# A change to a kernel

A Trainium2 kernel in raw Bass. Each change is traced through the code before it is run; then its result is given, and at the end why.

## The inputs

From the reference program:

~~~python
kernel_name = 'mk_hybrid_d1_jaxref_r8_67dea5'
~~~

The reference program's inputs, by name, type and shape:

~~~text
L0_attn_a_x: float32 [8, 512, 128]
L0_attn_a_Wi: float32 [128, 512]
L0_attn_a_bi: float32 [512]
L0_attn_a_Wx: float32 [256, 384]
L0_attn_a_bx: float32 [384]
L0_attn_a_Wdt: float32 [64, 256]
L0_attn_a_bdt: float32 [256]
L0_attn_a_A_log: float32 [256, 64]
L0_attn_a_Dp: float32 [256]
L0_attn_a_Wo: float32 [256, 128]
L0_attn_a_bo: float32 [128]
L0_attn_a_gamma: float32 [128]
L0_attn_a_beta: float32 [128]
L0_attn_b_Lambda_re: float32 [64]
L0_attn_b_Lambda_im: float32 [64]
L0_attn_b_B: float32 [64, 128, 2]
L0_attn_b_C: float32 [128, 64, 2]
L0_attn_b_D: float32 [128]
L0_attn_b_log_step: float32 [64, 1]
L0_ffn_Wg: float32 [128, 8]
L0_ffn_W1: float32 [8, 128, 256]
L0_ffn_W2: float32 [8, 128, 256]
L0_ffn_W3: float32 [8, 256, 128]
~~~

## The kernel

This version passes the check below.

~~~python
from contextlib import ExitStack
import concourse.bass as bass
from concourse import mybir
ALU = mybir.AluOpType
ACT = mybir.ActivationFunctionType
F32 = mybir.dt.float32
BF16 = mybir.dt.bfloat16
I32 = mybir.dt.int32
AX_X = mybir.AxisListType.X
NB, L, D = 8, 512, 128
DI, NS = 256, 64
E, HID = 8, 256
TT = L // 128
PAIRS = DI // 2
HALF = PAIRS // 2
QUADS, PER_QUAD = 4, 16
EPS = 1e-5
LOWEST = -1e30
D_RING, U_RING, UB_RING, W_RING, H_RING = 2, 1, 3, 3, 8
SUM_AT = 6
U_LEAD = 2
Y_LAG = 3
ADD_LAG = 1
PI = 3.141592653589793
MOE_AT = {1: 17, 2: 84}
QUARTER_SLOTS = {1: 9, 2: 9}
def tile_at(m, j):
    return QUARTER_SLOTS[m] * j // 4
def output_at(m, e):
    return tile_at(m, 2 * e + 1) + 1 + Y_LAG
S5_AT = MOE_AT[1] + output_at(1, E - 1) + ADD_LAG + 1
PRE_AT = 56
LN_AT = [PRE_AT - 6, 7, 11, S5_AT, MOE_AT[2] - 7]
ROUTE = 17
LOADS = 38
PE_STEPS = [
    (5, "post", "Y", "z"), (16, "post", "Y", "x1T"), (MOE_AT[1], "post", "Y", "lg1"),
    (S5_AT + 5, "post", "Y", "uT"), (S5_AT + 8, "post", "H", "P1"), (S5_AT + 8, "post", "G", "P2"),
    (S5_AT + 15, "post", "H", "s5"), (S5_AT + 18, "post", "Y", "s5t"),
    (MOE_AT[2] - 2, "post", "Y", "x3T"), (MOE_AT[2], "post", "Y", "lg2"),
] + [(PRE_AT + _n, "pre", _b, _name) for _n, _b, _name in (
    (0, "H", "xnT"), (2, "G", "in0"), (3, "X", "in1"), (4, "H", "in2"), (5, "G", "in3"), (9, "X", "draw"),
    (10, "H", "Bp"), (11, "G", "C0"), (12, "X", "C1"), (16, "G", "dt0"), (17, "X", "dt1"))]
for _m, _s in MOE_AT.items():
    PE_STEPS += [(_s + tile_at(_m, _j), "post", "HGX"[2 * _j % 3], f"h{_m}_{_j}") for _j in range(2 * E)]
    PE_STEPS += [(_s + tile_at(_m, _j) + 1, "post", "HGX"[(2 * _j + 1) % 3], f"g{_m}_{_j}") for _j in range(2 * E)]
    PE_STEPS += [(_s + output_at(_m, _e), "post", "Y", f"y{_m}_{_e}") for _e in range(E)]
PE_STEPS.sort(key=lambda s: (s[0], s[1] != "post"))
SLOT = {name: slot for slot, _, _, name in PE_STEPS}
BANK = {name: bank for _, _, bank, name in PE_STEPS}
def last_user(k, ring):
    return k - ring if k >= ring else max(j for j in range(PAIRS) if j % ring == k % ring) - PAIRS
def moe_pe(m):
    return sorted([(MOE_AT[m], "lg", 0)] + [(MOE_AT[m] + tile_at(m, j), "h", j) for j in range(2 * E)]
                  + [(MOE_AT[m] + tile_at(m, j) + 1, "g", j) for j in range(2 * E)]
                  + [(MOE_AT[m] + output_at(m, e), "y", e) for e in range(E)], key=lambda s: s[0])
def moe_v(m):
    return sorted([(MOE_AT[m] + tile_at(m, j) + 1, "h", j) for j in range(2 * E)]
                  + [(MOE_AT[m] + tile_at(m, j) + 2, "g", j) for j in range(2 * E)]
                  + [(MOE_AT[m] + output_at(m, e) + 1 + ADD_LAG, "y", e) for e in range(E)], key=lambda s: s[0])
class Turn:
    def __init__(self, b, pre, post, pres, posts):
        self.b, self.pre, self.post, self.pres, self.posts = b, pre, post, pres, posts
    def before(self, name):
        bank = BANK[name]
        steps = [s for s in PE_STEPS if s[2] == bank]
        per = {kind: sum(s[1] == kind for s in steps) for kind in ("pre", "post")}
        here = [s[3] for s in steps if (s[1] == "pre" and self.pre) or (s[1] == "post" and self.post)]
        return 1 + self.pres * per["pre"] + self.posts * per["post"] + here.index(name)
def both(one, other):
    left = [[next(g), g] for g in (one, other)]
    while left:
        first = min(left, key=lambda n: n[0])
        yield first[0]
        first[0] = next(first[1], None)
        left = [n for n in left if n[0] is not None]
def known(n, below):
    return isinstance(n, int) and n < below
def weave(pair, tasks):
    todo = [[t, next(t, None)] for t in tasks]
    for slot in range(PAIRS if pair else 0):
        pair(slot)
        for t in todo:
            while t[1] is not None and t[1] <= slot:
                t[1] = next(t[0], None)
    while any(t[1] is not None for t in todo):
        t = min((t for t in todo if t[1] is not None), key=lambda t: t[1])
        t[1] = next(t[0], None)
def hybrid_kernel(nc, x, Wi, bi, Wx, bx, Wdt, bdt, A_log, Dp, Wo, bo, gamma, beta, Lre, Lim, SB, SC, SD, log_step,
                  Wg, W1, W2, W3, c_ident, c_sel, c_wsum, c_rev, out):
    with ExitStack() as ctx:
        def sb(name, shape, dt=F32):
            return ctx.enter_context(nc.sbuf_tensor(name, shape, dt))
        def sem(name):
            return ctx.enter_context(nc.semaphore(name))
        wi = sb("wi", [128, 2 * DI]); wx = sb("wx", [128, 2, 2 * NS + DI]); wxb = sb("wxb", [128, 2, 128])
        wdt = sb("wdt", [NS, DI]); wo = sb("wo", [128, 2, D]); wg = sb("wg", [128, E])
        w1 = sb("w1", [128, E, HID]); w2 = sb("w2", [128, E, HID]); w3 = sb("w3", [128, E, 2, D])
        ident = sb("ident", [128, 128])
        sel = sb("sel", [96, PER_QUAD, 128], BF16)
        wsum = sb("wsum", [128, PER_QUAD, 32])
        rev = sb("rev", [128, E])
        hbi = sb("hbi", [128, 4]); bxd = sb("bxd", [NS, 1]); bxb = sb("bxb", [128, 1]); bxc = sb("bxc", [128, 2])
        bdts = sb("bdts", [128, 2]); dps_ = sb("dps_", [128, 2]); rows = sb("rows", [1, 3, D]); bcs = sb("bcs", [128, 3, D])
        ones1 = sb("ones1", [1, 128]); one_col = sb("one_col", [128, 1]); mhalf = sb("mhalf", [128, TT])
        al = sb("al", [128, 128]); nega = sb("nega", [128, 128])
        s5p = sb("s5p", [128, 3]); s5w = sb("s5w", [128, 32]); s5i = sb("s5i", [128, 1], I32)
        sbt = sb("sbt", [NS, D, 2]); sct = sb("sct", [128, NS, 2]); bb = sb("bb", [NS, 4, D])
        cc = sb("cc", [128, 2, 2, NS]); mb = sb("mb", [128, 2, 128]); mc = sb("mc", [128, 2, 128])
        cosT = sb("cosT", [128, L]); sinT = sb("sinT", [128, L]); rT = sb("rT", [128, L]); sdt = sb("sdt", [128, 1])
        xnew = sb("xnew", [128, TT, D]); xn = sb("xn", [128, TT, D]); xnT = sb("xnT", [128, L])
        th = sb("th", [128, 2, L]); vh = sb("vh", [128, 2, L]); xs = sb("xs", [128, 2, L]); sres = sb("sres", [128, 2, L])
        draw = sb("draw", [NS, L]); btmp = sb("btmp", [128, L]); cm = sb("cm", [128, 2, L])
        spa = sb("spa", [128, 2, L]); du = sb("du", [128, 2, 2, L])
        rest = sb("rest", [128, L]); parts = sb("parts", [128, 2, 3, 2, L], BF16)
        pdu = sb("pdu", [96, 2, 8, L], BF16); bdup = sb("bdup", [128, L])
        cg = sb("cg", [128, 2, L]); xd = sb("xd", [128, 2, L]); resa = sb("resa", [128, TT, D]); resb = sb("resb", [128, TT, D])
        ub = sb("ub", [128, UB_RING, L]); w = sb("w", [128, W_RING, L]); h = sb("h", [128, H_RING, L])
        yt = sb("yt", [128, L]); y3 = sb("y3", [128, 2, L])
        z = sb("z", [128, TT, D]); x1 = sb("x1", [128, TT, D]); nrm = sb("nrm", [128, TT, D]); nT = sb("nT", [128, L])
        bst = sb("bst", [128, 5, TT, 6]); bag = sb("bag", [128, 5, TT, 2]); var = sb("var", [128, 5, TT]); rs = sb("rs", [128, 5, TT])
        lg = sb("lg", [128, TT, E]); rt = sb("rt", [128, 8, TT, E]); rc = sb("rc", [128, 8, TT])
        tq = sb("tq", [128, 2, L]); sq = sb("sq", [128, 2, L]); aq = sb("aq", [128, 4, L])
        yT = sb("yT", [128, L])
        zt = [tq[:, 0, :], tq[:, 1, :], sq[:, 0, :], sq[:, 1, :]]
        banks = {n: ctx.enter_context(nc.psum_tensor("bank" + n, [128, 512], F32)) for n in "HGXY"}
        dtp = [ctx.enter_context(nc.psum_tensor(f"dtp{j}", [128, 512], F32)) for j in range(D_RING)]
        up = [ctx.enter_context(nc.psum_tensor(f"up{j}", [128, 512], F32)) for j in range(U_RING)]
        ys = ctx.enter_context(nc.psum_tensor("ys", [128, 512], F32))
        filled = {n: sem("filled" + n) for n in "HGXY"}
        drained = {n: sem("drained" + n) for n in "HGXY"}
        loads = sem("loads"); x_in = sem("x_in"); x_out = sem("x_out")
        ones_ready = sem("ones_ready"); angles_ready = sem("angles_ready"); matrices_ready = sem("matrices_ready")
        setup_done = sem("setup_done"); setup_chain = sem("setup_chain"); rows_spread = sem("rows_spread")
        matrices_turned = sem("matrices_turned"); setup_a = sem("setup_a")
        parts_in = [sem("parts_in0"), sem("parts_in1")]; ready = sem("ready")
        d_bc = sem("d_bc"); u_bc = sem("u_bc"); u_copied = sem("u_copied"); da = sem("da"); wq = sem("wq")
        scanned = sem("scanned"); summed = sem("summed"); ys_taken = sem("ys_taken")
        b_ready = sem("b_ready"); gate_ready = sem("gate_ready"); res_ready = sem("res_ready")
        st_s = [sem(f"st_s{k}") for k in range(5)]; ag_s = [sem(f"ag_s{k}") for k in range(5)]; var_s = [sem(f"var_s{k}") for k in range(5)]
        rs_s = [sem(f"rs_s{k}") for k in range(5)]; nrm_s = [sem(f"nrm_s{k}") for k in range(5)]
        th_s = sem("th_s"); silu_s = sem("silu_s"); abs_s = sem("abs_s"); e_s = sem("e_s"); ln_s = sem("ln_s")
        relu_s = sem("relu_s"); du_s = sem("du_s"); hi_s = sem("hi_s"); mid_s = sem("mid_s"); rest_s = sem("rest_s"); lo_s = sem("lo_s")
        yt_s = sem("yt_s"); y3_s = sem("y3_s"); z_s = sem("z_s"); zg_s = sem("zg_s"); x1_s = sem("x1_s")
        gap_s = sem("gap_s"); gap_e = sem("gap_e"); route = sem("route")
        tanh_s = sem("tanh_s"); added = sem("added")
        zt_s = sem("zt_s"); zb_s = sem("zb_s"); zs_s = sem("zs_s"); q1_s = sem("q1_s"); q2_s = sem("q2_s")
        s5_s = sem("s5_s"); x2_s = sem("x2_s"); x3_s = sem("x3_s"); x4_s = sem("x4_s")
        block = ctx.enter_context(nc.Block())
        def turns(eng, pre_a, scan, post):
            weave(None, [pre_a(Turn(-1, True, False, 0, 0))])
            scan(Turn(0, True, False, 1, 0))
            with eng.Fori(1, NB - 1) as b:
                scan(Turn(b, True, True, b + 1, b - 1))
            scan(Turn(NB - 1, False, True, NB, NB - 2))
            weave(None, [post(Turn(NB, False, True, NB, NB - 1))])
        def tasks_of(t, pre_a, post, extra=()):
            return ([post(t)] if t.post else []) + ([pre_a(t)] if t.pre else []) + list(extra)
        @block.sync
        def _(sp):
            sp.sem_inc(x_out, 16)
            loaded = []
            def load(dst, src):
                loaded.append(sp.dma_start(dst, src).then_inc(loads, 16))
            def load_columns(dst, src, at, n):
                for m in range(n):
                    load(dst[:, m:m + 1], src[at + 128 * m:at + 128 * (m + 1)].rearrange("(p a) -> p a", a=1))
            load(ident[:, :], c_ident)
            load(wi[:, :], Wi)
            load_columns(hbi, bi, 0, 4)
            sp.dma_start(xnew[:, :, :], x[0].rearrange("(a p) c -> p a c", p=128)).then_inc(x_in, 16)
            load(wx[:, :, :], Wx.rearrange("(k p) n -> p k n", p=128))
            load(wdt[:, :], Wdt)
            load(bxd[:, :], bx[0:NS].rearrange("(p a) -> p a", a=1))
            for j in range(2):
                load(bxb[64 * j:64 * j + 64, :], bx[NS:2 * NS].rearrange("(p a) -> p a", a=1))
            load_columns(bxc, bx, 2 * NS, 2)
            load_columns(bdts, bdt, 0, 2)
            load_columns(dps_, Dp, 0, 2)
            load(al[:, :], A_log.rearrange("(d j) n -> d (j n)", j=2))
            load(sel[:, :, :], c_sel.rearrange("k (i m) -> k i m", m=128))
            load(wsum[:, :, :], c_wsum.rearrange("k (i m) -> k i m", m=32))
            for n, v in enumerate((bo, gamma, beta)):
                load(rows[:, n, :], v.rearrange("(a n) -> a n", a=1))
            for j in range(2):
                for n, v in enumerate((Lre.rearrange("(p a) -> p a", a=1), Lim.rearrange("(p a) -> p a", a=1), log_step)):
                    load(s5p[64 * j:64 * j + 64, n:n + 1], v)
            load(sbt[:, :, :], SB)
            load(sct[:, :, :], SC)
            load(sdt[:, :], SD.rearrange("(p a) -> p a", a=1))
            load(wo[:, :, :], Wo.rearrange("(k p) n -> p k n", p=128))
            load(wg[:, :], Wg)
            load(rev[:, :], c_rev)
            load(w1[:, :, :], W1.rearrange("e c h -> c e h"))
            load(w2[:, :, :], W2.rearrange("e c h -> c e h"))
            load(w3[:, :, :, :], W3.rearrange("e (k p) c -> p e k c", p=128))
            assert len(loaded) == LOADS
            def send_parts(i, half):
                sp.wait_ge(lo_s, 4 * i + 2 * half + 2)
                for s in range(2):
                    for part in range(3):
                        for q in range(QUADS):
                            sp.dma_start(pdu[32 * part:32 * part + 32, s, 4 * half + q, :],
                                         parts[32 * q:32 * q + 32, s, part, half, :]).then_inc(parts_in[half], 16)
            def pre_a(t):
                i = t.b + 1
                if not known(t.b, 0):
                    sp.wait_ge(res_ready, 2 * i)
                    sp.dma_start(xnew[:, :, :], x[i].rearrange("(a p) c -> p a c", p=128)).then_inc(x_in, 16)
                    sp.wait_ge(u_bc, PAIRS * t.b + HALF)
                    sp.wait_ge(d_bc, PAIRS * t.b + HALF)
                send_parts(i, 0)
            def scan(t):
                if not known(t.b, 1):
                    sp.wait_ge(u_bc, PAIRS * t.b)
                    sp.wait_ge(d_bc, PAIRS * t.b)
                send_parts(t.b, 1)
                if t.pre:
                    pre_a(t)
                if t.post:
                    post(t)
            def post(t):
                c = t.b - 1
                sp.wait_ge(x4_s, c + 1)
                sp.dma_start(out[c].rearrange("(a p) c -> p a c", p=128), x1[:, :, :]).then_inc(x_out, 16)
            pre_a(Turn(-1, True, False, 0, 0))
            scan(Turn(0, True, False, 1, 0))
            with sp.Fori(1, NB - 1) as b:
                scan(Turn(b, True, True, b + 1, b - 1))
            scan(Turn(NB - 1, False, True, NB, NB - 2))
            post(Turn(NB, False, True, NB, NB - 1))
            sp.wait_ge(x_out, 16 * NB + 16)
        @block.tensor
        def _(pe):
            def claim(t, name):
                pe.wait_ge(drained[BANK[name]], t.before(name))
                return banks[BANK[name]]
            def is_filled(t, name, ins):
                ins.then_inc(filled[BANK[name]], 1)
            def turn_tiles(t, name, src):
                p = claim(t, name)
                for a in range(TT):
                    ins = nc.tensor.transpose(p[:, a * 128:(a + 1) * 128], src(a), ident[:, :])
                is_filled(t, name, ins)
            for n in "HGXY":
                pe.sem_inc(filled[n], 1)
            pe.wait_ge(loads, 16 * LOADS)
            pe.wait_ge(setup_a, 1)
            nc.tensor.transpose(up[0][:, 0:128], al[:, :], ident[:, :])
            pe.wait_ge(ones_ready, 1)
            nc.tensor.matmul(dtp[0][:, 0:3 * D], ones1[:, :], rows[:, :, :].rearrange("a n c -> a (n c)"),
                             start=True, stop=True).then_inc(rows_spread, 1)
            pe.wait_ge(matrices_ready, 1)
            for j in range(4):
                nc.tensor.transpose(dtp[1][:, j * 64:(j + 1) * 64], bb[:, j, :], ident[0:64, 0:64])
            for j in range(2):
                ins = nc.tensor.transpose(ys[:, j * 128:(j + 1) * 128], cc[:, j, :, :].rearrange("h c p -> h (c p)"), ident[:, :])
            ins.then_inc(matrices_turned, 1)
            pe.wait_ge(setup_done, 1)
            def pre_a(t):
                i = t.b + 1
                yield SLOT["xnT"]
                pe.wait_ge(nrm_s[0], 4 * i + 4)
                turn_tiles(t, "xnT", lambda a: xn[:, a, :])
                for m in range(4):
                    yield SLOT[f"in{m}"]
                    p = claim(t, f"in{m}")
                    if m == 0:
                        pe.wait_ge(drained[BANK["xnT"]], t.before("xnT") + 1)
                    is_filled(t, f"in{m}", nc.tensor.matmul(p[:, :], wi[:, m * 128:(m + 1) * 128], xnT[:, :],
                                                            start=True, stop=True))
                for name, lhs in (("draw", lambda k: wx[:, k, 0:NS]), ("Bp", lambda k: wxb[:, k, :]),
                                  ("C0", lambda k: wx[:, k, 2 * NS:2 * NS + 128]),
                                  ("C1", lambda k: wx[:, k, 2 * NS + 128:2 * NS + 256])):
                    yield SLOT[name]
                    p = claim(t, name)
                    if name == "draw":
                        pe.wait_ge(silu_s, 4 * i + 2)
                    o = p[0:NS, :] if name == "draw" else p[:, :]
                    for k in range(2):
                        ins = nc.tensor.matmul(o, lhs(k), xs[:, k, :], start=(k == 0), stop=(k == 1))
                    is_filled(t, name, ins)
                for m in range(2):
                    yield SLOT[f"dt{m}"]
                    p = claim(t, f"dt{m}")
                    if m == 0:
                        pe.wait_ge(drained[BANK["draw"]], t.before("draw") + 1)
                    is_filled(t, f"dt{m}", nc.tensor.matmul(p[:, :], wdt[:, m * 128:(m + 1) * 128], draw[:, :],
                                                            start=True, stop=True))
            def moe(t, m):
                c = t.b - 1
                lnk = {1: 2, 2: 4}[m]
                yield SLOT[f"x{2 * m - 1}T"]
                pe.wait_ge(nrm_s[lnk], 4 * c + 4)
                turn_tiles(t, f"x{2 * m - 1}T", lambda a: nrm[:, a, :])
                for slot, name, n in moe_pe(m):
                    yield slot
                    if name == "lg":
                        p = claim(t, f"lg{m}")
                        for a in range(TT):
                            ins = nc.tensor.matmul(p[:, a * E:(a + 1) * E], nT[:, a * 128:(a + 1) * 128], wg[:, :],
                                                   start=True, stop=True)
                        is_filled(t, f"lg{m}", ins)
                    elif name in "hg":
                        p, wt = claim(t, f"{name}{m}_{n}"), w1 if name == "h" else w2
                        is_filled(t, f"{name}{m}_{n}", nc.tensor.matmul(p[:, :], wt[:, n // 2, n % 2 * 128:n % 2 * 128 + 128],
                                                                        nT[:, :], start=True, stop=True))
                    else:
                        p = claim(t, f"y{m}_{n}")
                        for k in range(2):
                            pe.wait_ge(drained[BANK[f"g{m}_{2 * n + k}"]], t.before(f"g{m}_{2 * n + k}") + 1)
                        for a in range(TT):
                            for k in range(2):
                                ins = nc.tensor.matmul(p[:, a * 128:(a + 1) * 128], aq[:, (2 * n + k) % 4, a * 128:(a + 1) * 128],
                                                       w3[:, n, k, :], start=(k == 0), stop=(k == 1))
                        is_filled(t, f"y{m}_{n}", ins)
            def post(t):
                c = t.b - 1
                yield SLOT["z"]
                p = claim(t, "z")
                pe.wait_ge(y3_s, 2 * c + 2)
                for a in range(TT):
                    for k in range(2):
                        ins = nc.tensor.matmul(p[:, a * 128:(a + 1) * 128], y3[:, k, a * 128:(a + 1) * 128], wo[:, k, :],
                                               start=(k == 0), stop=(k == 1))
                is_filled(t, "z", ins)
                yield from moe(t, 1)
                yield SLOT["uT"]
                pe.wait_ge(nrm_s[3], 4 * c + 4)
                turn_tiles(t, "uT", lambda a: nrm[:, a, :])
                yield SLOT["P1"]
                for k, name in enumerate(("P1", "P2")):
                    p = claim(t, name)
                    if k == 0:
                        pe.wait_ge(drained[BANK["uT"]], t.before("uT") + 1)
                    is_filled(t, name, nc.tensor.matmul(p[:, :], mb[:, k, :], nT[:, :], start=True, stop=True))
                yield SLOT["s5"]
                p = claim(t, "s5")
                pe.wait_ge(q1_s, c + 1)
                nc.tensor.matmul(p[:, :], mc[:, 0, :], zt[0], start=True, stop=False)
                pe.wait_ge(q2_s, c + 1)
                is_filled(t, "s5", nc.tensor.matmul(p[:, :], mc[:, 1, :], zt[1], start=False, stop=True))
                yield SLOT["s5t"]
                pe.wait_ge(drained[BANK["s5"]], t.before("s5") + 1)
                turn_tiles(t, "s5t", lambda a: yT[:, a * 128:(a + 1) * 128])
                yield from moe(t, 2)
            def scan(t):
                K = PAIRS * t.b
                def sum_states(group):
                    i, half = group % PER_QUAD, group // PER_QUAD
                    pe.wait_ge(scanned, K + 4 * group + 4)
                    if i == 0 and not known(K + group, 1):
                        pe.wait_ge(ys_taken, 2 * t.b + half)
                    for q in range(QUADS):
                        ins = nc.tensor.matmul(ys[32 * q:32 * q + 32, :], wsum[:, i, :], h[:, (4 * group + q) % H_RING, :],
                                               start=(i == 0), stop=(i == PER_QUAD - 1))
                    ins.then_inc(summed, 1)
                def input_(k):
                    i, q, half = (k % HALF) // 4, k % 4, k // HALF
                    if k % HALF == 0:
                        pe.wait_ge(parts_in[half], 384 * t.b + 384)
                    last = last_user(k, U_RING)
                    if not known(K + last, 0):
                        pe.wait_ge(u_copied, K + last + 1)
                    nc.tensor.matmul(up[k % U_RING][:, :], sel[:, i, :], pdu[:, 1, 4 * half + q, :],
                                     start=True, stop=True).then_inc(u_bc, 1)
                def pair(k):
                    i, q, half = (k % HALF) // 4, k % 4, k // HALF
                    if k == 0:
                        for n in range(U_LEAD):
                            input_(n)
                    last = last_user(k, D_RING)
                    if not known(K + last, 0):
                        pe.wait_ge(scanned, K + last + 1)
                    nc.tensor.matmul(dtp[k % D_RING][:, :], sel[:, i, :], pdu[:, 0, 4 * half + q, :],
                                     start=True, stop=True).then_inc(d_bc, 1)
                    if k + U_LEAD < PAIRS:
                        input_(k + U_LEAD)
                    if k % 4 == SUM_AT % 4 and k >= SUM_AT:
                        sum_states((k - SUM_AT) // 4)
                def tail():
                    yield PAIRS
                    for group in range((PAIRS - 1 - SUM_AT) // 4 + 1, PAIRS // 4):
                        sum_states(group)
                weave(pair, [tail()] + tasks_of(t, pre_a, post))
            turns(pe, pre_a, scan, post)
        @block.scalar
        def _(act):
            A = nc.scalar.activation
            def got(t, name):
                act.wait_ge(filled[BANK[name]], t.before(name) + 1)
                return banks[BANK[name]]
            def copy_out(t, name, dst, src=None, func=ACT.Copy, **kw):
                p = got(t, name)
                A(dst, p[:, :] if src is None else src(p), func, **kw).then_inc(drained[BANK[name]], 1)
            act.wait_ge(loads, 16 * LOADS)
            A(al[:, :], al[:, :], ACT.Exp).then_inc(setup_a, 1)
            A(s5w[:, 0:1], s5p[:, 2:3], ACT.Exp).then_inc(setup_a, 1)
            act.wait_ge(angles_ready, 1)
            A(s5w[:, 3:4], s5w[:, 2:3], ACT.Exp).then_inc(setup_a, 1)
            A(s5w[:, 6:7], s5w[:, 4:5], ACT.Sin).then_inc(setup_a, 1)
            A(s5w[:, 7:8], s5w[:, 5:6], ACT.Sin).then_inc(setup_a, 1)
            act.wait_ge(setup_done, 1)
            def pre_a(t):
                i = t.b + 1
                yield SLOT["xnT"] + 1
                copy_out(t, "xnT", xnT[:, :])
                for m in range(4):
                    yield SLOT[f"in{m}"] + 1
                    p = got(t, f"in{m}")
                    if m >= 2:
                        act.wait_ge(silu_s, 4 * i + m - 1)
                    elif not known(i, 1):
                        act.wait_ge(silu_s, 4 * i)
                    A(th[:, m % 2, :], p[:, :], ACT.Tanh, bias=hbi[:, m:m + 1], scale=0.5).then_inc(th_s, 1)
                    A(vh[:, m % 2, :], p[:, :], ACT.Identity, bias=hbi[:, m:m + 1], scale=0.5)\
                        .then_inc(drained[BANK[f"in{m}"]], 1)
                yield SLOT["draw"] + 1
                copy_out(t, "draw", draw[:, :], lambda p: p[0:NS, :], ACT.Identity, bias=bxd[:, 0:1])
                yield SLOT["Bp"] + 1
                if not known(i, 1):
                    act.wait_ge(b_ready, i)
                    act.wait_ge(gate_ready, 4 * i)
                copy_out(t, "Bp", btmp[:, :], None, ACT.Identity, bias=bxb[:, 0:1])
                for m in range(2):
                    yield SLOT[f"C{m}"] + 1
                    copy_out(t, f"C{m}", cm[:, m, :], None, ACT.Identity, bias=bxc[:, m:m + 1])
                for m in range(2):
                    yield SLOT[f"dt{m}"] + 1
                    p = got(t, f"dt{m}")
                    if m == 0 and not known(i, 1):
                        act.wait_ge(du_s, 4 * i)
                    A(spa[:, m, :], p[:, :], ACT.Abs, bias=bdts[:, m:m + 1]).then_inc(abs_s, 1)
                yield SLOT["dt1"] + 2
                act.wait_ge(abs_s, 2 * i + 2)
                A(spa[:, :, :], spa[:, :, :], ACT.Exp, scale=-1.0).then_inc(e_s, 1)
                yield SLOT["dt1"] + 4
                act.wait_ge(e_s, i + 1)
                A(spa[:, :, :], spa[:, :, :], ACT.Ln, bias=one_col[:, 0:1]).then_inc(ln_s, 1)
                for half in range(2):
                    for s in range(2):
                        r = 4 * i + 2 * half + s
                        yield SLOT["dt1"] + 8 + 6 * half + 3 * s
                        act.wait_ge(du_s, r + 1)
                        if half == 0 and s == 0 and not known(i, 1):
                            act.wait_ge(parts_in[0], 384 * i)
                        if half == 1 and s == 0 and not known(i, 1):
                            act.wait_ge(parts_in[1], 384 * i)
                        A(parts[:, s, 0, half, :], du[:, s, half, :], ACT.Copy).then_inc(hi_s, 1)
                        yield SLOT["dt1"] + 10 + 6 * half + 3 * s
                        act.wait_ge(rest_s, r + 1)
                        A(parts[:, s, 1, half, :], rest[:, :], ACT.Copy).then_inc(mid_s, 1)
                act.wait_ge(drained[BANK["Bp"]], t.before("Bp") + 1)
            def moe(t, m):
                c = t.b - 1
                yield SLOT[f"x{2 * m - 1}T"] + 1
                copy_out(t, f"x{2 * m - 1}T", nT[:, :])
                for j in range(2 * E):
                    yield SLOT[f"h{m}_{j}"] + 1
                    p = got(t, f"h{m}_{j}")
                    if j >= 2:
                        act.wait_ge(drained[BANK[f"h{m}_{j - 2}"]], t.before(f"h{m}_{j - 2}") + 1)
                    A(tq[:, j % 2, :], p[:, :], ACT.Tanh, scale=0.5).then_inc(tanh_s, 1)
                    if j == 2:
                        act.wait_ge(gap_s, 2 * c + m)
                        A(rc[:, 5, :], rc[:, 4, :], ACT.Exp).then_inc(gap_e, 1)
            def post(t):
                yield from moe(t, 1)
                yield SLOT["uT"] + 1
                copy_out(t, "uT", nT[:, :])
                yield from moe(t, 2)
            def scan(t):
                K = PAIRS * t.b
                def input_(k):
                    act.wait_ge(u_bc, K + k + 1)
                    if not known(K + k, UB_RING):
                        act.wait_ge(wq, K + k - UB_RING + 1)
                    A(ub[:, k % UB_RING, :], up[k % U_RING][:, :], ACT.Copy).then_inc(u_copied, 1)
                def pair(k):
                    half, i, q = k // HALF, (k % HALF) // 4, k % 4
                    col = HALF * half + PER_QUAD * q + i
                    if k == 0:
                        if not known(K, 1):
                            act.wait_ge(wq, K)
                        A(bdup[:, :], btmp[:, :], ACT.Copy).then_inc(b_ready, 1)
                        for n in range(U_LEAD):
                            input_(n)
                    act.wait_ge(d_bc, K + k + 1)
                    A(dtp[k % D_RING][:, :], dtp[k % D_RING][:, :], ACT.Exp, scale=nega[:, col:col + 1]).then_inc(da, 1)
                    if k + U_LEAD < PAIRS:
                        input_(k + U_LEAD)
                weave(pair, tasks_of(t, pre_a, post))
            turns(act, pre_a, scan, post)
        @block.gpsimd
        def _(pool):
            def rstd(k, i, at):
                yield at
                pool.wait_ge(var_s[k], i + 1)
                nc.gpsimd.tensor_tensor(rs[:, k, :], var[:, k, :], mhalf[:, :], ALU.pow).then_inc(rs_s[k], 1)
            pool.wait_ge(loads, 16 * LOADS)
            pool.wait_ge(setup_done, 1)
            def pre_a(t):
                yield from rstd(0, t.b + 1, LN_AT[0] + 1)
            def post(t):
                for k in range(1, 5):
                    yield from rstd(k, t.b - 1, LN_AT[k] + 1)
            def scan(t):
                K = PAIRS * t.b
                def pair(k):
                    if k == 0:
                        pool.wait_ge(b_ready, t.b + 1)
                    pool.wait_ge(u_copied, K + k + 1)
                    if not known(K + k, W_RING):
                        pool.wait_ge(scanned, K + k - W_RING + 1)
                    nc.gpsimd.tensor_tensor(w[:, k % W_RING, :], ub[:, k % UB_RING, :], bdup[:, :], ALU.mult).then_inc(wq, 1)
                weave(pair, tasks_of(t, pre_a, post))
            turns(pool, pre_a, scan, post)
        @block.vector
        def _(v):
            V = nc.vector
            step = [0]
            def got(t, name):
                v.wait_ge(filled[BANK[name]], t.before(name) + 1)
                return banks[BANK[name]]
            def drain(name, ins):
                ins.then_inc(drained[BANK[name]], 1)
            def chain(ins):
                step[0] += 1
                ins.then_inc(setup_chain, 1)
                v.wait_ge(setup_chain, step[0])
            chain(V.memset(one_col[:, :], 1.0))
            chain(V.memset(mhalf[:, :], -0.5))
            chain(V.memset(ones1[:, :], 1.0))
            v.sem_inc(ones_ready, 1)
            v.wait_ge(loads, 16 * LOADS)
            chain(V.tensor_scalar(hbi[:, :], hbi[:, :], 0.5, None, ALU.mult))
            for k in range(2):
                for j in range(2):
                    chain(V.tensor_copy(wxb[:, k, 64 * j:64 * j + 64], wx[:, k, NS:2 * NS]))
            S = lambda n: s5w[:, n:n + 1]
            v.wait_ge(setup_a, 2)
            chain(V.tensor_scalar(S(1), s5p[:, 0:1], -1e-4, None, ALU.min))
            chain(V.tensor_tensor(S(2), S(1), S(0), ALU.mult))
            chain(V.tensor_tensor(S(8), s5p[:, 1:2], S(0), ALU.mult))
            chain(V.tensor_scalar(S(9), S(8), 1.0 / (2 * PI), None, ALU.mult))
            chain(V.tensor_copy(s5i[:, :], S(9)))
            chain(V.tensor_copy(S(10), s5i[:, :]))
            chain(V.scalar_tensor_tensor(S(8), S(10), -6.28125, S(8), ALU.mult, ALU.add))
            chain(V.scalar_tensor_tensor(S(8), S(10), -(2 * PI - 6.28125), S(8), ALU.mult, ALU.add))
            chain(V.tensor_scalar(S(4), S(8), 0.5, None, ALU.mult))
            chain(V.tensor_scalar(S(5), S(4), -1.0, None, ALU.mult))
            chain(V.tensor_tensor(S(5), S(4), S(5), ALU.max))
            chain(V.tensor_scalar(S(5), S(5), -1.0, PI / 2, ALU.mult, ALU.add))
            v.wait_ge(rows_spread, 1)
            chain(V.tensor_scalar(nega[:, :], up[0][:, 0:128], -1.0, None, ALU.mult))
            chain(V.tensor_copy(bcs[:, :, :].rearrange("p n c -> p (n c)"), dtp[0][:, 0:3 * D]))
            v.sem_inc(angles_ready, 1)
            v.wait_ge(setup_a, 5)
            c_, s_, er = S(11), S(12), S(3)
            chain(V.tensor_tensor(S(13), S(6), S(6), ALU.mult))
            chain(V.tensor_scalar(S(13), S(13), 2.0, None, ALU.mult))
            chain(V.tensor_scalar(c_, S(13), -1.0, 1.0, ALU.mult, ALU.add))
            chain(V.tensor_tensor(s_, S(6), S(7), ALU.mult))
            chain(V.tensor_scalar(s_, s_, 2.0, None, ALU.mult))
            chain(V.tensor_scalar(S(14), er, -1.0, None, ALU.add))
            chain(V.tensor_tensor(S(15), er, S(13), ALU.mult))
            chain(V.tensor_tensor(S(14), S(14), S(15), ALU.subtract))
            chain(V.tensor_tensor(S(15), er, s_, ALU.mult))
            chain(V.tensor_tensor(S(16), S(1), S(1), ALU.mult))
            chain(V.scalar_tensor_tensor(S(16), s5p[:, 1:2], s5p[:, 1:2], S(16), ALU.mult, ALU.add))
            chain(V.reciprocal(S(16), S(16)))
            chain(V.tensor_tensor(S(17), S(15), s5p[:, 1:2], ALU.mult))
            chain(V.scalar_tensor_tensor(S(17), S(14), S(1), S(17), ALU.mult, ALU.add))
            chain(V.tensor_tensor(S(17), S(17), S(16), ALU.mult))
            chain(V.tensor_tensor(S(18), S(14), s5p[:, 1:2], ALU.mult))
            chain(V.scalar_tensor_tensor(S(18), S(15), S(1), S(18), ALU.mult, ALU.subtract))
            chain(V.tensor_tensor(S(18), S(18), S(16), ALU.mult))
            fr, fi = s5w[0:NS, 17:18], s5w[0:NS, 18:19]
            chain(V.tensor_scalar(bb[:, 3, :], sbt[:, :, 1], fi, None, ALU.mult))
            chain(V.scalar_tensor_tensor(bb[:, 0, :], sbt[:, :, 0], fr, bb[:, 3, :], ALU.mult, ALU.subtract))
            chain(V.tensor_scalar(bb[:, 3, :], sbt[:, :, 0], fi, None, ALU.mult))
            chain(V.scalar_tensor_tensor(bb[:, 1, :], sbt[:, :, 1], fr, bb[:, 3, :], ALU.mult, ALU.add))
            chain(V.tensor_copy(bb[:, 2, :], bb[:, 1, :]))
            chain(V.tensor_scalar(bb[:, 3, :], bb[:, 0, :], -1.0, None, ALU.mult))
            chain(V.tensor_copy(cc[:, 0, 0, :], sct[:, :, 0]))
            chain(V.tensor_scalar(cc[:, 0, 1, :], sct[:, :, 1], -1.0, None, ALU.mult))
            chain(V.tensor_copy(cc[:, 1, 0, :], cc[:, 0, 1, :]))
            chain(V.tensor_scalar(cc[:, 1, 1, :], sct[:, :, 0], -1.0, None, ALU.mult))
            v.sem_inc(matrices_ready, 1)
            chain(V.memset(cosT[:, 0:1], 1.0))
            chain(V.memset(sinT[:, 0:1], 0.0))
            n = 1
            while n < L:
                chain(V.tensor_scalar(rT[:, 0:n], sinT[:, 0:n], s_, None, ALU.mult))
                chain(V.scalar_tensor_tensor(cosT[:, n:2 * n], cosT[:, 0:n], c_, rT[:, 0:n], ALU.mult, ALU.subtract))
                chain(V.tensor_scalar(rT[:, 0:n], cosT[:, 0:n], s_, None, ALU.mult))
                chain(V.scalar_tensor_tensor(sinT[:, n:2 * n], sinT[:, 0:n], c_, rT[:, 0:n], ALU.mult, ALU.add))
                chain(V.tensor_tensor(S(19), s_, s_, ALU.mult))
                chain(V.tensor_tensor(S(20), c_, s_, ALU.mult))
                chain(V.tensor_tensor(S(21), c_, c_, ALU.mult))
                chain(V.tensor_tensor(c_, S(21), S(19), ALU.subtract))
                chain(V.tensor_scalar(s_, S(20), 2.0, None, ALU.mult))
                n *= 2
            chain(V.tensor_scalar(rT[:, :], cosT[:, :], 0.0, er, ALU.mult, ALU.add))
            v.wait_ge(matrices_turned, 1)
            chain(V.tensor_copy(mb[:, :, :].rearrange("p n c -> p (n c)"), dtp[1][:, 0:256]))
            chain(V.tensor_copy(mc[:, :, :].rearrange("p n c -> p (n c)"), ys[:, 0:256]))
            for n in "HGXY":
                v.sem_inc(drained[n], 1)
            v.sem_inc(setup_done, 1)
            def layer_norm(k, i, at, src, dst):
                yield at
                for a in range(TT):
                    ins = V.bn_stats(bst[:, k, a, :], src[:, a, :]).then_inc(st_s[k], 1)
                v.wait_ge(st_s[k], 4 * i + 4)
                v.nop(nofuse=True)
                for a in range(TT):
                    ins = V.bn_aggr(bag[:, k, a, :], bst[:, k, a, :]).then_inc(ag_s[k], 1)
                v.wait_ge(ag_s[k], 4 * i + 4)
                V.tensor_scalar(var[:, k, :], bag[:, k, :, 1], EPS, None, ALU.add).then_inc(var_s[k], 1)
                yield at + 3
                v.wait_ge(rs_s[k], i + 1)
                for a in range(TT):
                    V.tensor_scalar(dst[:, a, :], src[:, a, :], bag[:, k, a, 0:1], rs[:, k, a:a + 1],
                                    ALU.subtract, ALU.mult).then_inc(nrm_s[k], 1)
            def pre_a(t):
                i = t.b + 1
                yield LN_AT[0]
                v.wait_ge(x_in, 16 * i + 16)
                if not known(i, 1):
                    v.wait_ge(res_ready, 2 * i)
                yield from layer_norm(0, i, LN_AT[0], xnew, xn)
                for m in range(4):
                    yield SLOT[f"in{m}"] + 2
                    v.wait_ge(th_s, 4 * i + m + 1)
                    v.wait_ge(drained[BANK[f"in{m}"]], t.before(f"in{m}") + 1)
                    dst = xs[:, m, :] if m < 2 else sres[:, m - 2, :]
                    V.scalar_tensor_tensor(dst, th[:, m % 2, :], 1.0, vh[:, m % 2, :], ALU.add, ALU.mult).then_inc(silu_s, 1)
                for m in range(2):
                    yield SLOT[f"dt{m}"] + 2
                    p = got(t, f"dt{m}")
                    v.wait_ge(abs_s, 2 * i + m + 1)
                    if m == 0 and not known(i, 1):
                        v.wait_ge(lo_s, 4 * i)
                    drain(f"dt{m}", V.tensor_scalar(du[:, 0, m, :], p[:, :], bdts[:, m:m + 1], 0.0, ALU.add, ALU.max))
                for half in range(2):
                    for s in range(2):
                        r = 4 * i + 2 * half + s
                        yield SLOT["dt1"] + 7 + 6 * half + 3 * s
                        if s == 0:
                            v.wait_ge(ln_s, i + 1)
                            v.wait_ge(drained[BANK[f"dt{half}"]], t.before(f"dt{half}") + 1)
                            V.tensor_tensor(du[:, 0, half, :], du[:, 0, half, :], spa[:, half, :], ALU.add).then_inc(du_s, 1)
                        else:
                            v.wait_ge(du_s, r)
                            v.wait_ge(silu_s, 4 * i + half + 1)
                            V.tensor_tensor(du[:, 1, half, :], du[:, 0, half, :], xs[:, half, :], ALU.mult).then_inc(du_s, 1)
                        yield SLOT["dt1"] + 9 + 6 * half + 3 * s
                        v.wait_ge(hi_s, r + 1)
                        if not known(r, 1):
                            v.wait_ge(lo_s, r)
                        V.tensor_tensor(rest[:, :], du[:, s, half, :], parts[:, s, 0, half, :], ALU.subtract).then_inc(rest_s, 1)
                        yield SLOT["dt1"] + 11 + 6 * half + 3 * s
                        v.wait_ge(mid_s, r + 1)
                        V.tensor_tensor(parts[:, s, 2, half, :], rest[:, :], parts[:, s, 1, half, :], ALU.subtract).then_inc(lo_s, 1)
                for m in range(2):
                    v.wait_ge(drained[BANK[f"C{m}"]], t.before(f"C{m}") + 1)
            def take_sums(b, half, t, at):
                yield at
                v.wait_ge(summed, PAIRS // 4 * b + HALF // 4 * (half + 1))
                v.wait_ge(gate_ready, 4 * b + 4)
                if not known(2 * b + half, 1):
                    v.wait_ge(y3_s, 2 * b + half)
                V.tensor_tensor(yt[:, :], ys[:, :], cg[:, half, :], ALU.mult).then_inc(ys_taken, 1)
                yield at + 1
                v.wait_ge(ys_taken, 2 * b + half + 1)
                if half == 0 and t.post:
                    v.wait_ge(filled[BANK["z"]], t.before("z") + 1)
                V.tensor_tensor(y3[:, half, :], yt[:, :], xd[:, half, :], ALU.add).then_inc(y3_s, 1)
            def pre_b(t):
                b = t.b
                yield 6
                if not known(b, 1):
                    v.wait_ge(y3_s, 2 * b)
                v.wait_ge(silu_s, 4 * b + 4)
                for half in range(2):
                    V.tensor_tensor(cg[:, half, :], cm[:, half, :], sres[:, half, :], ALU.mult).then_inc(gate_ready, 1)
                    V.scalar_tensor_tensor(xd[:, half, :], xs[:, half, :], dps_[:, half:half + 1], sres[:, half, :],
                                           ALU.mult, ALU.mult).then_inc(gate_ready, 1)
                yield 12
                if t.post:
                    v.wait_ge(x1_s, b)
                v.wait_ge(nrm_s[0], 4 * b + 4)
                V.tensor_tensor(resa[:, :, :], xn[:, :, :], bcs[:, 0:1, :].to_broadcast([128, TT, D]), ALU.add).then_inc(res_ready, 1)
                V.tensor_tensor(resb[:, :, :], xnew[:, :, :], bcs[:, 2:3, :].to_broadcast([128, TT, D]), ALU.add).then_inc(res_ready, 1)
            def routing(t, m):
                c = t.b - 1
                yield SLOT[f"lg{m}"] + 1
                p = got(t, f"lg{m}")
                drain(f"lg{m}", V.tensor_copy(lg[:, :, :].rearrange("p a e -> p (a e)"), p[:, 0:TT * E]))
                v.wait_ge(drained[BANK[f"lg{m}"]], t.before(f"lg{m}") + 1)
                done = [0]
                r0 = ROUTE * (2 * c + m - 1)
                def link(ins):
                    done[0] += 1
                    ins.then_inc(route, 1)
                    v.wait_ge(route, r0 + done[0])
                R = lambda n: rt[:, n, :, :]
                def bc(n):
                    return rc[:, n, :].unsqueeze(2).to_broadcast([128, TT, E])
                revb = rev[:, :].unsqueeze(1).to_broadcast([128, TT, E])
                src = lg[:, :, :]
                for n in range(2):
                    link(V.tensor_reduce(rc[:, n, :], src, AX_X, ALU.max))
                    link(V.tensor_tensor(R(0), src, bc(n), ALU.is_equal))
                    link(V.tensor_tensor(R(0), R(0), revb, ALU.mult))
                    link(V.tensor_reduce(rc[:, 2 + n, :], R(0), AX_X, ALU.max))
                    link(V.tensor_tensor(R(1 + n), R(0), bc(2 + n), ALU.is_equal))
                    if n == 0:
                        link(V.scalar_tensor_tensor(R(3), R(1), LOWEST, lg[:, :, :], ALU.mult, ALU.add))
                        src = R(3)
                        yield SLOT[f"lg{m}"] + 2
                V.tensor_tensor(rc[:, 4, :], rc[:, 1, :], rc[:, 0, :], ALU.subtract).then_inc(gap_s, 1)
                yield SLOT[f"lg{m}"] + 6
                v.wait_ge(gap_e, 2 * c + m)
                link(V.tensor_scalar(rc[:, 6, :], rc[:, 5, :], 1.0, 2.0, ALU.add, ALU.mult))
                link(V.reciprocal(rc[:, 6, :], rc[:, 6, :]))
                link(V.tensor_tensor(rc[:, 7, :], rc[:, 6, :], rc[:, 5, :], ALU.mult))
                link(V.tensor_tensor(R(4), R(1), bc(6), ALU.mult))
                link(V.tensor_tensor(R(5), R(2), bc(7), ALU.mult))
                link(V.tensor_tensor(R(4), R(4), R(5), ALU.add))
                assert done[0] == ROUTE
            def moe_tiles(t, m):
                c = t.b - 1
                n0 = (TT - 1) * E * (2 * c + m - 1)
                for slot, name, n in moe_v(m):
                    yield slot
                    if name == "h":
                        p = got(t, f"h{m}_{n}")
                        v.wait_ge(tanh_s, 4 * E * c + 2 * E * (m - 1) + n + 1)
                        drain(f"h{m}_{n}", V.scalar_tensor_tensor(sq[:, n % 2, :], tq[:, n % 2, :], 1.0, p[:, :],
                                                                  ALU.add, ALU.mult))
                    elif name == "g":
                        p = got(t, f"g{m}_{n}")
                        v.wait_ge(drained[BANK[f"h{m}_{n}"]], t.before(f"h{m}_{n}") + 1)
                        if n >= 4:
                            v.wait_ge(filled["Y"], t.before(f"y{m}_{n // 2 - 2}") + 1)
                        drain(f"g{m}_{n}", V.tensor_tensor(aq[:, n % 4, :], sq[:, n % 2, :], p[:, :], ALU.mult))
                    else:
                        p = got(t, f"y{m}_{n}")
                        if n >= 1:
                            v.wait_ge(added, n0 + (TT - 1) * n)
                            v.wait_ge(drained["Y"], t.before(f"y{m}_{n - 1}") + 1)
                        for a in range(TT):
                            ins = V.scalar_tensor_tensor(x1[:, a, :], p[:, a * 128:(a + 1) * 128], rt[:, 4, a, n:n + 1],
                                                         x1[:, a, :], ALU.mult, ALU.add)
                            if a < TT - 1:
                                ins.then_inc(added, 1)
                        drain(f"y{m}_{n}", ins)
                v.wait_ge(added, n0 + (TT - 1) * E)
                v.wait_ge(drained["Y"], t.before(f"y{m}_{E - 1}") + 1)
            def post(t):
                c = t.b - 1
                yield from take_sums(c, 1, t, 2)
                yield SLOT["z"] + 2
                p = got(t, "z")
                v.wait_ge(res_ready, 2 * c + 2)
                drain("z", V.tensor_tensor(z[:, :, :].rearrange("p a c -> p (a c)"), p[:, :],
                                           resa[:, :, :].rearrange("p a c -> p (a c)"), ALU.add))
                v.wait_ge(drained[BANK["z"]], t.before("z") + 1)
                yield from layer_norm(1, c, LN_AT[1], z, nrm)
                yield LN_AT[1] + 4
                v.wait_ge(nrm_s[1], 4 * c + 4)
                V.tensor_tensor(nrm[:, :, :], nrm[:, :, :], bcs[:, 1:2, :].to_broadcast([128, TT, D]), ALU.mult).then_inc(zg_s, 1)
                yield LN_AT[1] + 4
                v.wait_ge(zg_s, c + 1)
                v.wait_ge(x_out, 16 * c + 16)
                V.tensor_tensor(x1[:, :, :], nrm[:, :, :], resb[:, :, :], ALU.add).then_inc(x1_s, 1)
                v.wait_ge(x1_s, c + 1)
                yield from layer_norm(2, c, LN_AT[2], x1, nrm)
                yield from both(moe_tiles(t, 1), routing(t, 1))
                flat = lambda ap: ap[:, :, :].rearrange("p a c -> p (a c)")
                yield from layer_norm(3, c, LN_AT[3], x1, nrm)
                yield SLOT["P1"] + 1
                p1, p2 = got(t, "P1"), got(t, "P2")
                drain("P1", V.tensor_tensor(zt[2], p1[:, :], cosT[:, :], ALU.mult))
                drain("P2", V.tensor_tensor(zt[3], p2[:, :], sinT[:, :], ALU.mult))
                yield SLOT["P1"] + 2
                v.wait_ge(drained[BANK["P1"]], t.before("P1") + 1)
                v.wait_ge(drained[BANK["P2"]], t.before("P2") + 1)
                V.tensor_tensor(zt[2], zt[2], zt[3], ALU.add).then_inc(zb_s, 1)
                yield SLOT["P1"] + 3
                v.wait_ge(zb_s, c + 1)
                V.tensor_tensor_scan(zt[3], rT[:, :], zt[2], 0.0, ALU.mult, ALU.add).then_inc(zs_s, 1)
                yield SLOT["P1"] + 4
                v.wait_ge(zs_s, c + 1)
                V.tensor_tensor(zt[0], zt[3], cosT[:, :], ALU.mult).then_inc(q1_s, 1)
                yield SLOT["P1"] + 5
                V.tensor_tensor(zt[1], zt[3], sinT[:, :], ALU.mult).then_inc(q2_s, 1)
                yield SLOT["s5"] + 1
                p = got(t, "s5")
                drain("s5", V.scalar_tensor_tensor(yT[:, :], nT[:, :], sdt[:, 0:1], p[:, :], ALU.mult, ALU.add))
                yield SLOT["s5t"] + 1
                p = got(t, "s5t")
                drain("s5t", V.tensor_tensor(flat(x1), flat(x1), p[:, :], ALU.add))
                v.wait_ge(drained[BANK["s5t"]], t.before("s5t") + 1)
                yield from layer_norm(4, c, LN_AT[4], x1, nrm)
                yield from both(moe_tiles(t, 2), routing(t, 2))
                v.sem_inc(x4_s, 1)
            def scan(t):
                K = PAIRS * t.b
                def pair(k):
                    v.wait_ge(da, K + k + 1)
                    v.wait_ge(wq, K + k + 1)
                    if not known(K + k, H_RING):
                        v.wait_ge(summed, (PAIRS // 4) * t.b + (k - H_RING) // 4 + 1)
                    V.tensor_tensor_scan(h[:, k % H_RING, :], dtp[k % D_RING][:, :], w[:, k % W_RING, :], 0.0,
                                         ALU.mult, ALU.add).then_inc(scanned, 1)
                weave(pair, [pre_b(t), take_sums(t.b, 0, t, HALF + SUM_AT - 1)] + tasks_of(t, pre_a, post))
            turns(v, pre_a, scan, post)
_INS = ['L0_attn_a_x', 'L0_attn_a_Wi', 'L0_attn_a_bi', 'L0_attn_a_Wx', 'L0_attn_a_bx', 'L0_attn_a_Wdt', 'L0_attn_a_bdt',
        'L0_attn_a_A_log', 'L0_attn_a_Dp', 'L0_attn_a_Wo', 'L0_attn_a_bo', 'L0_attn_a_gamma', 'L0_attn_a_beta',
        'L0_attn_b_Lambda_re', 'L0_attn_b_Lambda_im', 'L0_attn_b_B', 'L0_attn_b_C', 'L0_attn_b_D', 'L0_attn_b_log_step',
        'L0_ffn_Wg', 'L0_ffn_W1', 'L0_ffn_W2', 'L0_ffn_W3']
def kernel(**inputs):
    import ml_dtypes
    import numpy as _np
    import concourse.bacc as _bacc
    from concourse import mybir as _mybir
    from concourse.bass_utils import run_bass_kernel_spmd as _run
    i, r, col = _np.arange(16)[None, :, None], _np.arange(96)[:, None, None] % 32, _np.arange(128)[None, None, :]
    sel = (r == 2 * i + col // 64).astype(ml_dtypes.bfloat16).reshape(96, 16 * 128)
    p, c32 = _np.arange(128)[:, None, None], _np.arange(32)[None, None, :]
    wsum = (c32 == 2 * i + p // 64).astype(_np.float32).reshape(128, 16 * 32)
    rev = _np.broadcast_to(8.0 - _np.arange(8), (128, 8)).astype(_np.float32)
    constants = {"c_ident": _np.eye(128, dtype=_np.float32), "c_sel": sel, "c_wsum": wsum, "c_rev": rev}
    nc = _bacc.Bacc("TRN2", target_bir_lowering=False, num_devices=1)
    arrays, args = {}, []
    for name, a in [(n, inputs[n]) for n in _INS] + list(constants.items()):
        a = _np.ascontiguousarray(a)
        arrays[f"in_{name}_dram"] = a
        args.append(nc.dram_tensor(f"in_{name}_dram", a.shape, _mybir.dt.from_np(a.dtype), kind="ExternalInput").ap())
    args.append(nc.dram_tensor("out_0_dram", (8, 512, 128), _mybir.dt.float32, kind="ExternalOutput").ap())
    hybrid_kernel(nc, *args)
    r = _run(nc, [arrays], core_ids=[0])
    return r.results[0]["out_0_dram"]
~~~

## The check

Each version is built for the chip and then run in the instruction-level simulator with its race detector on. The run must end, and the outputs must be finite and agree with the reference within bounds. A version can fail by a data race, a semaphore race, a deadlock, NaN or inf, wrong values, a read of memory that it has not written, or a refusal by the build. The simulator fills memory that was never written with NaN and refuses most reads of bytes that still belong to an earlier tile. The race detector takes semaphore waits and drains, with what follows from them, as order. Queue order serves between TensorE's matmuls and transposes, except in the row-tile case below; on another engine it does not order a compute instruction's write after an earlier compute instruction's read, whatever the distance. It also counts as data races, when nothing orders them, two engines on one PSUM bank and 32-partition quadrant, reads included; two matmuls from different row tiles of one tiling mode into one bank and quadrant; and two Pool instructions in which different Q7 cores both read or both write the same 16 partitions, the cores being counted from each operand's start partition. A wait on an engine's compute instruction covers its earlier compute instructions. Most reads of SBUF or PSUM bytes last written under another tensor's name are refused, padding included.

## Change 1, to the kernel above

~~~diff
--- before.py
+++ after.py
@@ -22,14 +22,14 @@
 Y_LAG = 3
 ADD_LAG = 1
 PI = 3.141592653589793
-MOE_AT = {1: 17, 2: 84}
-QUARTER_SLOTS = {1: 9, 2: 9}
+MOE_AT = {1: 17, 2: 87}
+QUARTER_SLOTS = {1: 10, 2: 9}
 def tile_at(m, j):
     return QUARTER_SLOTS[m] * j // 4
 def output_at(m, e):
     return tile_at(m, 2 * e + 1) + 1 + Y_LAG
 S5_AT = MOE_AT[1] + output_at(1, E - 1) + ADD_LAG + 1
-PRE_AT = 56
+PRE_AT = 58
 LN_AT = [PRE_AT - 6, 7, 11, S5_AT, MOE_AT[2] - 7]
 ROUTE = 17
 LOADS = 38
~~~

### Trace

1. Hunk by hunk.
- `MOE_AT[2]` 84→87 moves lg2, x3T, every h2/g2/y2 step and `LN_AT[4]`.
- `QUARTER_SLOTS[1]` 9→10 spreads h1/g1/y1 and, through `S5_AT`, moves uT, P1, P2, s5, s5t and `LN_AT[3]`.
- `PRE_AT` 56→58 moves xnT, in0..3, draw, Bp, C0, C1, dt0, dt1 and `LN_AT[0]`.
- Banks touched are H, G, X and Y, with the `filled`/`drained` counts from `Turn.before`. No shape or size changes.

2. Slots by hand. `tile_at(1, j)` is 0, 2, 5, 7, 10, ..., 35, 37. `output_at(1, 7)` = 37+1+3 = 41. `S5_AT` = 17+41+1+1 = 60 (before: 56). So uT is 65, P1/P2 68, s5 75, s5t 78. Pre: xnT 58, in0..in3 60..63, draw 67, Bp 68, C0 69, C1 70, dt0 74, dt1 75. MoE 2: lg2 87, last g 121, y2_7 at 124, its add at 126, below 128.

3. Does the first MoE still get its routing in time? Vector finishes routing at slot 23, where it waits `gap_e`. ScalarE makes it after h1_2, now at slot 17+5+1 = 23. h1_2 is filled at PE slot 22 in bank G, whose last user g1_0 was drained at Vector slot 19. In `both`, Vector's h1_2 precedes routing at the tie, and it needs only the tanh, which precedes the gap Exp. The first output add is at 25. No cycle here.

4. Do the aq reuse and Y still work? g1_4 on Vector at 29 waits for y1_0, filled at PE slot 23, which needs g1_1 from Vector slot 21. The last add is Vector slot 60, and `layer_norm(3...)` follows at 60 in the same generator. nrm comes at 63 and uT at 65. Closed.

5. Bank H around the S5 part, in `PE_STEPS` order: xnT 58, in2 62, P1 68, Bp 68, s5 75. The tie is settled by `s[1] != "post"`, so P1 comes first. Previously P1 was 64 and Bp 66. The rank counts agree with program order, since `tasks_of` lists post before pre_a. No count mismatch, but can PE afford both claims in one slot?

6. PE at slot 68 of turn b=1, the first with pre and post. `weave` runs `pair(68)`, then post: P1 into H, P2 into G. P1 needs uT drained, which ScalarE does at slot 66. Post next yields 75. Then pre_a yields 68 for Bp and runs at once: `pe.wait_ge(drained[BANK[name]], t.before(name))`, a count that includes the drain of P1.

7. Who drains P1? Only Vector: `yield SLOT["P1"] + 1`, slot 69, then `drain("P1", ...)`. Vector's `weave` calls `pair(69)` before any task with slot 69. That pair does `v.wait_ge(da, K + k + 1)`, so da ≥ 128+70 = 198. ScalarE raises da to 198 in its own `pair(69)`, after `act.wait_ge(d_bc, K + k + 1)`, d_bc ≥ 198. The only increment to 198 is the `dtp` matmul in PE's `pair(69)`. PE is still in slot 68's tasks at Bp's claim, and its queue issues in order.

8. Is there any lead that lets d_bc run ahead? `U_LEAD` covers only `input_`, which increments u_bc; the decay matmul is issued in `pair(k)` itself. So d_bc stops at 197. Could Vector drain P1 earlier? Its post task last ran at 63 (nrm of layer norm 3), and the next yield is 69. Could other H drains raise the count? xnT and in2 are already counted, and no later H step can be filled. The cycle is PE Bp claim → Vector P1 drain → Vector `pair(69)` → ScalarE `pair(69)` → PE `pair(69)`. It does not close by itself.

9. Remaining places. C0 (69) follows P2 (68) in G, and P2's drain is also at Vector slot 69, so PE at 69 has already issued `pair(69)`; that one is satisfiable. s5 at 75 needs q2 from Vector slot 73 and Bp's drain from ScalarE slot 69. x3T at 85 needs nrm from Vector slot 83. The split tasks end at 95, inside the turn. Turn 0 has no post, so P1 is absent and it runs through.

10. Weighing: one fault, certain on every schedule, met at slot 68 of the first looped turn. The bank order keeps races and wrong data out before that point. The forecast is that the engines stop waiting on each other at Bp's claim of bank H.

Verdict before the run: it deadlocks (chance of passing: 3 in 100).

### Result

The version deadlocked.

~~~text
DeadlockException: Deadlock detected!
simulate(): machine quiescent with 16 timeline(s) still parked — deadlock:
  Core 0: DVE waits for ACT, ACT waits for PE, PE waits for DVE.
  The program has branches, so an instruction said to be still to come may never run.
  Core 0: DVE is stuck at I-10241 (EventSemaphore, just before kernel.py:817): da (Sem125) is 197 and must be >= 198. ACT I-4798 (Activation, kernel.py:489) adds 1 on each pass of its loop, and ACT is stuck in that loop at I-5431; 255 more instructions would add to it.
  Core 0: ACT is stuck at I-5431 (Activation, kernel.py:489): d_bc (Sem122) is 197 and must be >= 198. PE I-1072 (Matmult, kernel.py:375) adds 1 on each pass of its loop, and PE is stuck in that loop at I-1911; 255 more instructions would add to it.
  Core 0: PE is stuck at I-1911 (Matmult, kernel.py:281): drainedH (Sem104) is 20 and must be >= 21. DVE I-9466 (TensorScalarPtr, kernel.py:741) adds 1 on each pass of its loop, and DVE is stuck in that loop at I-10241; 74 more instructions would add to it.
  Core 0: PL is stuck at I-7597 (EventSemaphore, just before kernel.py:515): u_copied (Sem124) is 199 and must 
~~~

## Trying a fix

Steps 6 to 8 found it: `drainedH` stuck at 20 of 21 is PE's Bp claim missing P1's drain; `da` and `d_bc` stuck at 197 of 198 are the two `pair(69)` waits. Bp needs a later slot than P1; `PRE_AT = 60` also restores the pre tasks' old distance to `S5_AT`.

~~~diff
--- before.py
+++ after.py
@@ -30,5 +30,5 @@
     return tile_at(m, 2 * e + 1) + 1 + Y_LAG
 S5_AT = MOE_AT[1] + output_at(1, E - 1) + ADD_LAG + 1
-PRE_AT = 58
+PRE_AT = 60
 LN_AT = [PRE_AT - 6, 7, 11, S5_AT, MOE_AT[2] - 7]
 ROUTE = 17
~~~

P1 stays at 68 and is drained at Vector slot 69; Bp moves to 70 and C0 to 71, so PE has already issued `pair(69)`. H becomes xnT 60, in2 64, P1 68, Bp 70, s5 75, with counts rebuilt from `PE_STEPS`. The new risk is the shorter distance to the second MoE, but dt1 at 77 drains at 79, before 87, and the splits end at 97, inside the turn. No second fault is expected. Chance of passing: 93 in 100.

The patched version passed the check.

The pass confirms that, with Bp at 70, P1's drain at slot 69 comes in time; the patched version was not run on a chip. It cures the fault and adds no wait. It keeps both MoE edits but moves the pre tasks by four slots instead of two. "Bp needs a later slot than P1" is too narrow: a separation may also put Bp earlier. Moving P1 and P2 to `S5_AT + 7` is another place, not run.

## Why change 1 failed

The deciding rule comes from the code: `weave` calls the pair of a slot before that slot's tasks, so a Vector drain placed behind the next slot's pair cannot serve a claim that PE makes before it issues its own pair of that next slot. Before the change P1 was at 64, its drain at 65 and Bp at 66. A chip would hang too (not run): the waits are real semaphore waits that can never be met, which the Trainium skill's page on debugging hangs names as a cause.

The trace in hindsight. The forecast was right. Steps 5 to 8 decided it, and they hold: the slot tie in bank H, P1's drain held behind `pair(69)`, and no lead on `dtp`. The message confirms the three engines and turn b = 1. The result settles that turn 0 and the earlier slots of turn 1 run through. Step 9's checks of slots after 68 were not run in the failing version in a turn with both pre and post, and the patched version moves the pre slots among them.

To carry over. When slot constants of interleaved tasks move, list each bank's users in issue order, and check that the earlier user's drain sits in a slot whose pair does not need a pair that the claiming engine has still to issue.
